# A change to a kernel

A Trainium2 kernel in raw Bass. Each change is traced through the code before it is run; then its result is given, and at the end why.

## The inputs

The reference program's inputs, by name, type and shape:

~~~text
x: float32 [64, 128, 128]
adj: float32 [128, 128]
L0_gnn_Wg0: float32 [128, 128]
L0_gnn_bg0: float32 [128]
L0_gnn_Wg1: float32 [128, 128]
L0_gnn_bg1: float32 [128]
L0_gnn_Wih: float32 [4, 512, 128]
L0_gnn_Whh: float32 [4, 512, 128]
L0_gnn_bih: float32 [4, 512]
L0_gnn_bhh: float32 [4, 512]
L1_gnn_W1: float32 [128, 128]
L1_gnn_b1: float32 [128]
L1_gnn_W2: float32 [128, 128]
L1_gnn_b2: float32 [128]
L2_gnn_W: float32 [3, 128, 128]
L2_gnn_bias: float32 [128]
L3_gnn_Wqkv: float32 [128, 384]
L3_gnn_Wo: float32 [128, 128]
~~~

## The kernel

This version passes the check below. Parts that the changes do not touch are left out, as marked.

~~~python
from contextlib import ExitStack
import concourse.bass as bass
from concourse import mybir
F32 = mybir.dt.float32
ALU = mybir.AluOpType
ACT = mybir.ActivationFunctionType
AX_ = mybir.AxisListType
N = 128
GB = 4
GW = GB * N
SKIPS = 4
PTS = 16
H = N // 2
SEG = 8
REFINE = 2
SWEEPS = 2
LN_EPS = 1e-5
NEG = -1e30
TINY = 1e-30
E2_MIN = 1e-14
CLUSTER = 0.25
GUARD = 1e-24
VECTOR_FROM = (3, 2)
EPS_LAPACK = 2.0 ** -24
def build(nc, x, adj, Wg0, bg0, Wg1, bg1, Wih, Whh, bih, bhh, W1, b1, W2, b2, W3, b3, Wqkv, Wo, out):
    B = x.shape[0]
    G = B // GB
    T = B * N
    with ExitStack() as ctx:
        sbuf = lambda name, shape: ctx.enter_context(nc.sbuf_tensor(name, shape, F32))
        sem = lambda name: ctx.enter_context(nc.semaphore(name))
        bank = [ctx.enter_context(nc.psum_tensor(f"bank{i}", [128, 512], F32)) for i in range(8)]
# ... lines 33 to 37 left out
        nhalf = sbuf("nhalf", [N, GB])
# ... lines 39 to 41 left out
        AQ = sbuf("AQ", [N, 2 * N])
# ... lines 43 to 59 left out
        QFB = sbuf("QFB", [N, 2, N])
        RFB = sbuf("RFB", [N, 2, N])
        gam, onehot, dxs = sbuf("gam", [N, N]), sbuf("onehot", [N, N]), sbuf("dxs", [N, N])
        zdn, zup, zt = sbuf("zdn", [N, N]), sbuf("zup", [N, N]), sbuf("zt", [N, N])
        es = sbuf("es", [N, 64])
        VT, U, UT = sbuf("VT", [N, N]), sbuf("U", [N, N]), sbuf("UT", [N, N])
# ... lines 66 to 71 left out
        b1_col, b2_rep, b3_rep = sbuf("b1_col", [N, 1]), sbuf("b2_rep", [N, N]), sbuf("b3_rep", [N, N])
        NPG = 4 * SKIPS
# ... lines 74 to 87 left out
        NA = ("agg", "lin", "lin1", "mix")
# ... lines 89 to 91 left out
        cmp_read = sem("cmp_read")
        waited = sem("waited")
        aggA = [cell[:, (3 * L + 0) * GW:(3 * L + 1) * GW] for L in range(2)]
        linA = [cell[:, (3 * L + 1) * GW:(3 * L + 2) * GW].rearrange("p (b n) -> p b n", n=N) for L in range(2)]
        lin1A = [cell[:, (3 * L + 2) * GW:(3 * L + 3) * GW].rearrange("p (b n) -> p b n", n=N) for L in range(2)]
        def slots(t, n):
            return [t[:, i * GW:(i + 1) * GW].rearrange("p (b n) -> p b n", n=N) for i in range(n)]
        free = slots(cell, 8) + slots(hprev, 8)
        for t in (gates[0], gates[1]):
            free += slots(t[:, :, :].rearrange("p k w -> p (k w)"), 4)
        for t in (pivots, cmpb):
            free += slots(t[:, :, :].rearrange("p i f -> p (i f)"), 4)
        take = lambda: [free.pop(0) for L in range(2)]
        HS, X1, P0, P1, P2 = (take() for _ in range(5))
        X2, Y0, Y1, Y2, XT, XM, VV, SC, OUTB = (take() for _ in range(9))
        stats = [sbuf(f"stats{L}", [N, GB, 6]) for L in range(2)]
        mv, ve, rstd = ([[sbuf(f"{n}{i}{L}", [N, GB] + w) for L in range(2)] for i in range(4)]
                        for n, w in (("mv", [2]), ("ve", []), ("rstd", [])))
        smax, ssum, srec = ([sbuf(f"{n}{L}", [N, GB]) for L in range(2)] for n in ("smax", "ssum", "srec"))
        NB = ("back", "agg", "lin", "lout", "spec", "split0", "split1", "split2", "mixs", "xT", "qk", "val", "score",
              "attT", "att")
        pB, rB = {n: sem("pB_" + n) for n in NB}, {n: sem("rB_" + n) for n in NB}
        hid_copied, bias3_added, sm_in, sm_max, sm_exp, sm_rec = (sem(n) for n in
            ("hid_copied", "bias3_added", "sm_in", "sm_max", "sm_exp", "sm_rec"))
        LN = [{n: sem(f"ln{i}_{n}") for n in ("in", "stat", "aggr", "ve", "rstd", "out")} for i in range(4)]
        out_stored = [sem("out_stored0"), sem("out_stored1")]
        FUNC = {0: ACT.Sigmoid, 1: ACT.Sigmoid, 2: ACT.Tanh, 3: ACT.Sigmoid}
        ORDER = {3: (0, 2, 3), 4: (0, 2, 1, 3)}
        bank1 = lambda L, k: bank[2 * L + k]
        bank2 = lambda L, k: bank[4 + 2 * L + k]
        byg = lambda b: b[:, :].rearrange("p (b n) -> p b n", n=N)
        def halves(eng, body):
            body(0, True, False, 1)
            body(2, True, True, 2)
            with eng.Fori(4, G - 1, 2) as g:
                body(g, True, True, 0)
            body(G, False, True, 0)
        def windows(p, g, s):
            v4 = hid[:, :].rearrange("p (b t) -> p b t", t=N)[:, :, 0:N // p * p]
            v4 = v4.rearrange("p b (w q) -> p b w q", q=p)
            return v4[:, bass.ds(g * PER[p], PER[p]), :, s]
        def cells(t, p, g, lane):
            W = PER[p] * (N // p)
            return t[:, lane * W:(lane + 1) * W] if p == 1 else t[:, bass.ds(g * W, W)]
        def lstm_cells(eng, by):
            muls = 0
            for p, s, nb, nw, ng, by_, u0, ug, n0 in stages:
                if by_ != by:
                    continue
                n, W = B // nb, nb * nw
                def hidden(g, lane):
                    eng.wait_ge(tanh_done, ug + g + 1)
                    o, tc = gates[lane][:, ng - 1, 0:W], tanhc[lane][:, 0:W]
                    if s < p - 1:
                        dst = cells(hprev, p, g, lane)
                    else:
                        dst = windows(p, g, s)
                        o, tc = (a.rearrange("p (b w) -> p b w", w=nw) for a in (o, tc))
                    eng.sem_inc(waited, 1)
                    eng.tensor_tensor(dst, o, tc, ALU.mult).then_inc(h_done[by], 1)
                def unit(g, first):
                    for lane in range(2):
                        c = cells(cell, p, g + lane, lane)
                        gi, gg, gf = (gates[lane][:, k, 0:W] for k in range(3))
                        eng.wait_ge(gate_read, n0 + (g + lane) * ng + 2)
                        eng.sem_inc(waited, 1)
                        if s == 0:
                            eng.tensor_tensor(c, gi, gg, ALU.mult).then_inc(c_done[by], 1)
                        else:
                            m = muls + 2 * (g + lane)
                            eng.tensor_tensor(gi, gi, gg, ALU.mult).then_inc(c_mul[by], 1)
                            eng.wait_ge(gate_read, n0 + (g + lane) * ng + 3)
                            eng.sem_inc(waited, 1)
                            eng.tensor_tensor(c, gf, c, ALU.mult).then_inc(c_mul[by], 1)
                            eng.wait_ge(c_mul[by], m + 2)
                            eng.sem_inc(waited, 1)
                            eng.tensor_tensor(c, c, gi, ALU.add).then_inc(c_done[by], 1)
                        if not (first and lane == 0):
                            hidden(g + lane - 1, 1 - lane)
                pairs(eng, n, unit)
                hidden(n - 1, 1)
                if s > 0:
                    muls += 2 * n
        def pairs(eng, n, body):
            body(0, True)
            with eng.Fori(2, n - 1, 2) as g:
                body(g, False)
        PER = {1: GB, 2: 2 * GB, 3: 2 * GB, 4: 4 * GB}
        stages, units, ngates = [], [0, 0], 0
        for p in range(1, SKIPS + 1):
            for s in range(p):
                by = int((p, s) >= VECTOR_FROM)
                ng = 3 if s == 0 else 4
                stages.append((p, s, PER[p], N // p, ng, by, units[by], sum(units), ngates))
                units[by] += B // PER[p]
                ngates += ng * (B // PER[p])
        NGATES = ngates
        CMP_AFTER = 6
        const_ready = sem("const_ready")
        e_vec, e_ten, e_pool = sem("e_vec"), sem("e_ten"), sem("e_pool")
        S = {n: sem(n) for n in ("hh_step", "sums_done", "norm_done", "pcol_done", "prep_done", "vrep_done")}
        step_sems = range(S["hh_step"].num, S["vrep_done"].num + 1)
        assert len(step_sems) == len(S)
        S.update({n: sem(n) for n in ("col_ready", "ns_ready", "v_ready", "qrep_done", "q_upd")})
        NSTEP, UNROLL, PAIR_STEPS = N - 2, 7, 14
# ... lines 197 to 201 left out
        S_rq = {n: sem("rq_" + n) for n in ("n2", "rn")}
# ... lines 203 to 209 left out
        out_g = out.rearrange("b t d -> t b d")
        @block.sync
        def _(sp):
            sp.dma_start(adj_sb[:, :], adj).then_inc(ld_adj, 16)
            for dst, src in ((Wg0_sb, Wg0), (Wg1_sb, Wg1), (bg0_row, bg0.unsqueeze(0)), (bg1_row, bg1.unsqueeze(0))):
                sp.dma_start(dst[:, :], src).then_inc(ld_first, 16)
            def load_first(g, first):
                for L in range(2):
                    if not first:
                        sp.wait_ge(pA["agg"], g + L - 1)
                    sp.dma_start(xs[L][:, :, :], x_g[:, bass.ds((g + L) * GB, GB), :]).then_inc(ld_x[L], 16)
            load_first(0, True)
            sp.dma_start(wnat[:, 0:NPG, :], Wih.rearrange("p (g u) i -> u (p g) i", g=4)).then_inc(ld_lstm, 16)
            sp.dma_start(wnat[:, NPG:2 * NPG, :], Whh.rearrange("p (g u) i -> u (p g) i", g=4)).then_inc(ld_lstm, 16)
            sp.dma_start(b_nat[:, 0, :], bih.rearrange("p (g u) -> (p g) u", g=4)).then_inc(ld_lstm, 16)
            sp.dma_start(b_nat[:, 1, :], bhh.rearrange("p (g u) -> (p g) u", g=4)).then_inc(ld_lstm, 16)
            for dst, src in ((W1_sb, W1), (W2_sb, W2), (Wo_sb, Wo)):
                sp.dma_start(dst[:, :], src).then_inc(ld_w, 16)
            sp.dma_start(W3_sb[:, :, :], W3.rearrange("k f o -> f k o")).then_inc(ld_w, 16)
            sp.dma_start(Wqkv_sb[:, :, :], Wqkv.rearrange("c (k d) -> c k d", k=3)).then_inc(ld_w, 16)
            sp.dma_start(b1_col[:, :], b1.unsqueeze(1)).then_inc(ld_w, 16)
            sp.dma_start(b2_rep[:, :], b2.unsqueeze(0).broadcast_to([N, N])).then_inc(ld_w, 16)
            sp.dma_start(b3_rep[:, :], b3.unsqueeze(0).broadcast_to([N, N])).then_inc(ld_w, 16)
            with sp.Fori(2, G - 1, 2) as g:
                load_first(g, False)
            def load_again(g, first):
                for L in range(2):
                    if first:
                        sp.wait_ge(pA["agg"], G)
                    else:
                        sp.wait_ge(LN[0]["in"], g + L - 1)
                    sp.dma_start(xs[L][:, :, :], x_g[:, bass.ds((g + L) * GB, GB), :]).then_inc(ld_x[L], 16)
            pairs(sp, G, load_again)
        @block.scalar
        def _(act):
            act.wait_ge(rows_done, 1)
            act.activation(rows_row[:, :, :], bank[6][0:1, 0:N].unsqueeze(1).broadcast_to([1, GB, N]), ACT.Copy)\
                .then_inc(rows_read, 1)
            def first_layer(g, first):
                for name, k, func in (("agg", 0, ACT.Copy), ("lin", 1, ACT.Relu), ("lin1", 0, ACT.Copy), ("mix", 1, ACT.Relu)):
                    for L in range(2):
                        src = bank[first_bank[2 * L + k]][:, :]
                        dst = {"agg": aggA[L], "lin": linA[L], "lin1": lin1A[L],
                               "mix": hid[:, bass.ds((g + L) * GW, GW)]}[name]
                        if name.startswith("lin"):
                            src = src.rearrange("p (b n) -> p b n", n=N)
                        act.wait_ge(pA[name], g + L + 1)
                        act.activation(dst, src, func).then_inc(rA[name], 1)
            pairs(act, G, first_layer)
            for i in range(8):
                dst = (WihT if i < 4 else WhhT)[:, 4 * (i % 4):4 * (i % 4) + 4, :]
                act.wait_ge(wt_done, i + 1)
                act.activation(dst, bank[first_bank[i % 4]][:, :].rearrange("p (m j) -> p m j", j=N), ACT.Copy)\
                    .then_inc(wt_read, 1)
            act.wait_ge(setup_done, 1)
            act.activation(WqkvT[:, :, :], bank[first_bank[0]][:, 0:3 * N].rearrange("p (m j) -> p m j", j=N), ACT.Copy)\
                .then_inc(setup_read, 1)
            act.wait_ge(setup_done, 2)
            act.activation(b_col[:, :], bank[first_bank[1]][:, 0:NPG], ACT.Copy).then_inc(setup_read, 1)
            act.wait_ge(setup_done, 3)
            act.activation(Wqk[:, :], bank[first_bank[3]][:, 0:N], ACT.Copy).then_inc(setup_read, 1)
            act.activation(Wvo[:, :], bank[first_bank[3]][:, N:2 * N], ACT.Copy).then_inc(setup_read, 1)
            for q, (p, s, nb, nw, ng, by, u0, ug, n0) in enumerate(stages):
                n = B // nb
                def tanh(g, lane):
                    act.wait_ge(c_done[by], u0 + g + 1)
                    act.activation(tanhc[lane][:, 0:nb * nw], cells(cell, p, g, lane), ACT.Tanh).then_inc(tanh_done, 1)
                def unit(g, first):
                    for lane in range(2):
                        if not first:
                            act.wait_ge(h_done[by], u0 + g + lane - 1)
                        elif q > 0:
                            before = stages[q - 1]
                            act.wait_ge(h_done[before[5]], before[6] + B // before[2] + lane - 1)
                        for k, gate in enumerate(ORDER[ng]):
                            act.wait_ge(gate_done, n0 + (g + lane) * ng + k + 1)
                            act.activation(gates[lane][:, k, 0:nb * nw], bank[4 * lane + k][:, 0:nb * nw], FUNC[gate],
                                           bias=b_col[:, 4 * (p - 1) + gate:4 * (p - 1) + gate + 1])\
# ... lines 288 to 292 left out
            def later(g, spectral, attention, first):
                def evac(half, name, dst, k, func=ACT.Copy, **kw):
                    if not (spectral if half == 1 else attention):
                        return
                    for L in range(2):
                        src = byg((bank1 if half == 1 else bank2)(L, k))
                        act.wait_ge(pB[name], g + L + 1 - 2 * (half - 1))
                        act.activation(dst[L], src, func, **kw).then_inc(rB[name], 1)
                evac(2, "split0", Y0, 0)
                evac(2, "split1", Y1, 1)
                evac(2, "split2", Y2, 0)
                evac(1, "agg", P0, 1)
                evac(1, "lin", P1, 0, ACT.Relu, bias=b1_col[:, 0:1])
                evac(2, "xT", XT, 0)
                evac(2, "qk", XM, 1)
                evac(2, "val", VV, 0)
                if attention:
                    for L in range(2):
                        act.wait_ge(sm_max, g + L - 1)
                        for b in range(GB):
                            ins = act.activation(SC[L][:, b, :], SC[L][:, b, :], ACT.Exp, bias=smax[L][:, b:b + 1],
                                                 accum_out=ssum[L][:, b:b + 1])
                        ins.then_inc(sm_exp, 1)
                evac(2, "attT", Y0, 0)
                if attention:
                    for L in range(2):
                        act.wait_ge(LN[3]["out"], g + L - 1)
                        act.dma_start(out_g[:, bass.ds((g + L - 2) * GB, GB), :], OUTB[L]).then_inc(out_stored[L], 16)
            halves(act, later)
            for L in range(2):
                act.wait_ge(out_stored[L], 16 * (G // 2))
        @block.gpsimd
        def _(pool):
            for t in (ident, sub, below, ones):
                pool.memset(t[:, :], 0.0 if t in (ident, sub) else 1.0).then_inc(e_pool, 1)
            pool.memset(masks[:, :, :], 1.0).then_inc(e_pool, 1)
            pool.memset(half[:, :], 0.5).then_inc(e_pool, 1)
            pool.memset(nhalf[:, :], -0.5).then_inc(e_pool, 1)
            pool.iota(iota_f[:, :], pattern=[[1, N]], base=0, channel_multiplier=0,
                      allow_small_or_imprecise_dtypes=True).then_inc(const_ready, 1)
# ... lines 333 to 345 left out
            pool.wait_ge(e_vec, 6)
            pool.tensor_tensor(hs[:, 4:5], hs[:, 3:4], nhalf[:, 0:1], ALU.pow).then_inc(e_pool, 1)
            with pool.Fori(0, NSTEP - UNROLL + 1, UNROLL) as k0:
                for i in range(UNROLL):
                    pool.wait_ge(S["ns_ready"], k0 + i + 1)
                    pool.tensor_tensor(hs[:, 9:10], hs[:, 8:9], half[:, 0:1], ALU.pow).then_inc(S["norm_done"], 1)
            pool.wait_ge(e_vec, 3)
            pool.tensor_tensor(adj3T[:, 0:N], adjT[:, :], ident[:, :], ALU.mult).then_inc(e_pool, 1)
            pool.tensor_tensor(adj3T[:, N:2 * N], adjT[:, :], below[:, :], ALU.mult).then_inc(e_pool, 1)
            pool.wait_ge(e_pool, 10)
            pool.tensor_tensor(adj3T[:, 2 * N:3 * N], adjT[:, :], adj3T[:, 0:N], ALU.subtract).then_inc(e_pool, 1)
            pool.wait_ge(e_pool, 11)
            pool.tensor_tensor(adj3T[:, 2 * N:3 * N], adj3T[:, 2 * N:3 * N], adj3T[:, N:2 * N], ALU.subtract)\
                .then_inc(e_pool, 1)
            pool.affine_select(out=mask[:, :], in_=adj_sb[:, :], compare_op=ALU.is_ge, fill=NEG, base=0,
                               pattern=[[-1, N]], channel_multiplier=1).then_inc(e_pool, 1)
            lstm_cells(pool, 0)
            pool.wait_ge(S_rq["n2"], 1)
            pool.tensor_tensor(es[:, 11:12], es[:, 10:11], nhalf[:, 0:1], ALU.pow).then_inc(S_rq["rn"], 1)
            def later(g, spectral, attention, first):
                def root(i, val):
                    for L in range(2):
                        pool.wait_ge(LN[i]["ve"], val + L)
                        pool.tensor_tensor(rstd[i][L][:, :], ve[i][L][:, :], nhalf[:, 0:GB], ALU.pow)\
                            .then_inc(LN[i]["rstd"], 1)
                if spectral:
                    for L in range(2):
                        if first != 1:
                            pool.wait_ge(pB["back"], g + L - 1)
                            pool.sem_inc(waited, 1)
                        pool.tensor_copy(HS[L], hid[:, bass.ds((g + L) * GW, GW)].rearrange("p (b n) -> p b n", n=N))\
                            .then_inc(hid_copied, 1)
                    root(0, g + 1)
                if attention:
                    for L in range(2):
                        pool.wait_ge(pB["split2"], g + L - 1)
                        pool.tensor_tensor(X2[L], X2[L], b3_rep[:, :].unsqueeze(1).broadcast_to([N, GB, N]), ALU.add)\
                            .then_inc(bias3_added, 1)
                    root(2, g - 1)
                if spectral:
                    root(1, g + 1)
                if attention:
                    root(3, g - 1)
            pool.wait_ge(h_done[1], units[1])
            halves(pool, later)
        @block.tensor
        def _(pe):
            pe.wait_ge(const_ready, 7)
            pe.wait_ge(ld_adj, 16)
# ... lines 395 to 407 left out
            pe.matmul(bank[7][:, 0:N], vwide, AQ[:, N:2 * N], start=True, stop=True).then_inc(S["qrep_done"], 1)
            def first_layer(g, first):
                bk = lambda L, k: bank[first_bank[2 * L + k]]
                cols = lambda b: slice(b * N, (b + 1) * N)
                for L in range(2):
                    pe.wait_ge(ld_x[L], 8 * g + 16)
                    for b in range(GB):
                        mm = pe.matmul(bk(L, 0)[:, cols(b)], xs[L][:, b, :], adjT[:, :], start=True, stop=True)
                        if b == GB - 1:
                            mm.then_inc(pA["agg"], 1)
                        yield
                for L in range(2):
                    pe.wait_ge(rA["agg"], g + L + 1)
                    if first:
                        pe.wait_ge(ld_first, 64)
# ... lines 423 to 499 left out
            def eigenvectors():
                pe.wait_ge(vec_ready, 1)
                pe.transpose(bank[3][:, 0:N], zt[:, :], ident[:, :]).then_inc(e_ten, 1)
                pe.wait_ge(vt_ready, 1)
                pe.matmul(bank[4][:, 0:N], AQ[:, N:2 * N], VT[:, :], start=True, stop=True)
                pe.matmul(bank[5][:, 0:N], VT[:, :], AQ[:, N:2 * N], start=True, stop=True)
                pe.transpose(bank[3][:, N:2 * N], AQ[:, N:2 * N], ident[:, :]).then_inc(e_ten, 1)
                for r in range(REFINE):
                    pe.wait_ge(rf_in, 4 * r + 1)
                    pe.matmul(bank[4][:, 0:N], lap[:, :], U[:, :], start=True, stop=True)
                    pe.matmul(bank[3][:, 0:N], U[:, :], U[:, :], start=True, stop=True).then_inc(rf_AU, 1)
                    pe.wait_ge(rf_in, 4 * r + 2)
                    pe.matmul(bank[5][:, 0:N], U[:, :], AX[:, :], start=True, stop=True).then_inc(rf_B, 1)
                    pe.wait_ge(rf_in, 4 * r + 3)
                    pe.matmul(bank[6][:, 0:N], ones[:, :], deg_row[:, :], start=True, stop=True).then_inc(rf_lam, 1)
                    pe.wait_ge(rf_in, 4 * r + 4)
                    pe.matmul(bank[4][:, 0:N], UT[:, :], E[:, :], start=True, stop=True)
                    pe.matmul(bank[6][:, 0:N], E[:, :], UT[:, :], start=True, stop=True).then_inc(rf_UE, 1)
                pe.wait_ge(rf_in, 4 * REFINE + 1)
                pe.matmul(bank[3][:, 0:N], U[:, :], Qn[:, :], start=True, stop=True).then_inc(e_ten, 1)
                pe.wait_ge(lam_in, 1)
                pe.matmul(bank[2][:, 0:1], ones[:, :], es[:, 20:21], start=True, stop=True).then_inc(lam_out, 1)
                pe.wait_ge(vec_signed, 1)
                pe.transpose(bank[4][:, 0:N], UT[:, :], ident[:, :]).then_inc(e_ten, 1)
            h_base = {}
            for q, (p, s, nb, nw, ng, by, u0, ug, n0) in enumerate(stages):
                n, W = B // nb, nb * nw
                if q > 0 and by != stages[q - 1][5]:
                    pe.wait_ge(gate_read, n0)
                    eigenvectors()
                    pe.wait_ge(eig_done, 1)
                fewer = min(ng, stages[q - 1][4]) if q else ng
                def unit(g, first):
                    for lane in range(2):
                        u = g + lane
# ... lines 535 to 546 left out
                        if s > 0:
                            pe.wait_ge(h_done[stages[q - 1][5]], stages[q - 1][6] + u + 1)
                            for k, gate in enumerate(ORDER[ng]):
                                pe.matmul(out_k[k], WhhT[:, 4 * (p - 1) + gate, :], cells(hprev, p, u, lane),
                                          start=False, stop=True).then_inc(gate_done, 1)
                if p == 1:
                    unit(0, True)
# ... lines 554 to 570 left out
            def later(g, spectral, attention, first):
                one = lambda L: g + L + 1
                two = lambda L: g + L - 1
                def each(half, name, k, lhsT, rhs, waits):
                    if not (spectral if half == 1 else attention):
                        return
                    for L in range(2):
                        for s in waits:
                            pe.wait_ge(s, (one if half == 1 else two)(L))
                        bk = (bank1 if half == 1 else bank2)(L, k)
                        for b in range(GB):
                            o = bk[:, b * N:(b + 1) * N]
                            if rhs is None:
                                mm = pe.transpose(o, lhsT[L][:, b, :], ident[:, :])
                            else:
                                mm = pe.matmul(o, lhsT[L][:, b, :], rhs(L, b), start=True, stop=True)
                        mm.then_inc(pB[name], 1)
                def whole(half, name, k, lhsT, src, waits):
                    if not (spectral if half == 1 else attention):
                        return
                    for L in range(2):
                        for s in waits:
                            pe.wait_ge(s, (one if half == 1 else two)(L))
                        bk = (bank1 if half == 1 else bank2)(L, k)
                        pe.matmul(bk[:, :], lhsT, flat(src[L]), start=True, stop=True).then_inc(pB[name], 1)
                adj_k = lambda k: (lambda L, b: adj3T[:, k * N:(k + 1) * N])
                each(1, "back", 0, HS, None, [hid_copied])
                each(2, "split0", 0, X2, adj_k(0), [LN[1]["out"]])
                each(2, "split1", 1, X2, adj_k(1), [])
                each(2, "split2", 0, X2, adj_k(2), [rB["split0"]])
                each(1, "agg", 1, X1, lambda L, b: U[:, :], [LN[0]["out"]])
                if attention:
                    for L in range(2):
                        pe.wait_ge(rB["split1"], two(L))
                        pe.wait_ge(rB["split2"], two(L))
                        for b in range(GB):
                            for k, Y in enumerate((Y0, Y1, Y2)):
                                mm = pe.matmul(bank2(L, 1)[:, b * N:(b + 1) * N], Y[L][:, b, :], W3_sb[:, k, :],
                                               start=k == 0, stop=k == 2)
                        mm.then_inc(pB["mixs"], 1)
                whole(1, "lin", 0, W1_sb[:, :], P0, [rB["agg"]])
                each(1, "lout", 1, P1, lambda L, b: W2_sb[:, :], [rB["lin"]])
                each(2, "xT", 0, X2, None, [LN[2]["out"]])
                whole(2, "qk", 1, Wqk[:, :], XT, [rB["xT"]])
                each(2, "val", 0, XT, lambda L, b: Wvo[:, :], [])
                each(2, "score", 1, XM, lambda L, b: XT[L][:, b, :], [rB["qk"]])
                whole(1, "spec", 0, UT[:, :], P2, [rB["lout"]])
                each(2, "attT", 0, SC, None, [sm_exp, rB["val"]])
                each(2, "att", 1, Y0, lambda L, b: VV[L][:, b, :], [rB["attT"]])
            halves(pe, later)
        @block.vector
        def _(v):
            n = [0]
            def step(ins):
                n[0] += 1
                ins.then_inc(e_vec, 1)
                v.wait_ge(e_vec, n[0])
            v.wait_ge(const_ready, 7)
# ... lines 629 to 649 left out
            A, QT = AQ[:, 0:N], AQ[:, N:2 * N]
# ... lines 651 to 655 left out
            def at_col(t, k):
                return t[:, bass.ds(k, 1)]
            def masked(k):
                return masks[:, bass.ds(k, 1), :].rearrange("p a b -> p (a b)")
            def update_q(k):
                v.wait_ge(S["qrep_done"], k + 1)
                return v.scalar_tensor_tensor(QT, bank[7][:, 0:N], u1, QT, ALU.mult, ALU.add).then_inc(S["q_upd"], 1)
            def householder(k, i, c):
                def own(ins):
                    nonlocal c
                    c += 1
                    ins.then_inc(S["hh_step"], 1)
                    return c
                at_A = own(update_a2())
# ... lines 670 to 713 left out
            def update_a2():
                return v.scalar_tensor_tensor(A, v_rep[:, :], u2, A, ALU.mult, ALU.add)
# ... lines 716 to 789 left out
                def __init__(self, sem):
                    self.sem, self.c = sem, 0
                def __call__(self, ins):
                    self.c += 1
                    ins.then_inc(self.sem, 1)
                    v.wait_ge(self.sem, self.c)
                def end(self):
                    v.sem_clear(range(self.sem.num, self.sem.num + 1))
# ... lines 798 to 870 left out
            v.scalar_tensor_tensor(gam[:, :], zt[:, :], 1.0, zt[:, :], ALU.mult, ALU.mult,
                                   accum_out=es[:, 10:11]).then_inc(S_rq["n2"], 1)
            v.wait_ge(S_rq["rn"], 1)
            v.tensor_scalar(zt[:, :], zt[:, :], es[:, 11:12], None, ALU.mult).then_inc(vec_ready, 1)
            v.wait_ge(e_ten, 5)
# ... lines 876 to 882 left out
            for r in range(REFINE):
# ... lines 884 to 912 left out
                v.tensor_tensor(U[:, :], U[:, :], bank[4][:, 0:N], ALU.add).then_inc(rf_chain, 1)
                v.tensor_tensor(UT[:, :], UT[:, :], bank[6][:, 0:N], ALU.add).then_inc(rf_chain, 1)
                v.wait_ge(rf_chain, 3 * r + 3)
                v.sem_inc(rf_in, 1)
# ... lines 917 to 939 left out
            step(v.tensor_scalar(es[:, 54:57], es[:, 50:53], es[:, 53:54], None, ALU.is_gt))
            def choose(dst, cond, a, b):
                step(v.tensor_tensor(es[:, 58:59], a, b, ALU.subtract))
                step(v.scalar_tensor_tensor(dst, es[:, 58:59], cond, b, ALU.mult, ALU.add))
# ... lines 944 to 950 left out
            choose(e(36), e(46), e(35), e(34))
            choose(e(37), e(54), e(24), e(36))
            step(v.tensor_scalar(e(37), e(37), -1.0, None, ALU.mult))
            v.tensor_scalar(UT[:, :], UT[:, :], e(37), None, ALU.mult).then_inc(vec_signed, 1)
            v.wait_ge(e_ten, 8)
            v.tensor_copy(U[:, :], bank[4][:, 0:N]).then_inc(eig_done, 1)
            lstm_cells(v, 1)
            def later(g, spectral, attention, first):
                def val(i, L):
                    return g + L + 1 if i < 2 else g + L - 1
                def norm_in(i, L, src):
                    sm = LN[i]
                    v.wait_ge(sm["in"], val(i, L))
                    for b in range(GB):
                        ins = v.bn_stats(stats[L][:, b, :], src[L][:, b, :])
                    ins.then_inc(sm["stat"], 1)
                    v.wait_ge(sm["stat"], val(i, L))
                    v.sem_inc(waited, 1)
                    for b in range(GB):
                        ins = v.bn_aggr(mv[i][L][:, b, :], stats[L][:, b, :])
                    ins.then_inc(sm["aggr"], 1)
                    v.wait_ge(sm["aggr"], val(i, L))
                    v.tensor_scalar(ve[i][L][:, :], mv[i][L][:, :, 1], LN_EPS, None, ALU.add).then_inc(sm["ve"], 1)
                def norm_out(i, src, dst):
                    sm = LN[i]
                    for L in range(2):
                        v.wait_ge(sm["rstd"], val(i, L))
                        for b in range(GB):
                            ins = v.tensor_scalar(dst[L][:, b, :], src[L][:, b, :], mv[i][L][:, b, 0:1],
                                                  rstd[i][L][:, b:b + 1], ALU.subtract, ALU.mult)
                        ins.then_inc(sm["out"], 1)
                if spectral:
                    for L in range(2):
                        v.wait_ge(pB["back"], val(0, L))
                        if first != 1:
                            v.wait_ge(LN[1]["out"], g + L - 1)
                        v.wait_ge(ld_x[L], 16 * (G // 2) + 8 * g + 16)
                        v.tensor_tensor(X1[L], byg(bank1(L, 0)), xs[L][:, :, :], ALU.add).then_inc(LN[0]["in"], 1)
                        norm_in(0, L, X1)
                    norm_out(0, X1, X1)
                if attention:
                    for L in range(2):
                        v.wait_ge(pB["mixs"], val(2, L))
                        v.wait_ge(bias3_added, val(2, L))
                        v.tensor_tensor(X2[L], byg(bank2(L, 1)), X2[L], ALU.add).then_inc(LN[2]["in"], 1)
                        norm_in(2, L, X2)
                    norm_out(2, X2, X2)
                if spectral:
                    for L in range(2):
                        v.wait_ge(pB["lout"], val(1, L))
                        v.tensor_tensor(P2[L], byg(bank1(L, 1)), b2_rep[:, :].unsqueeze(1).broadcast_to([N, GB, N]),
                                        ALU.add).then_inc(rB["lout"], 1)
                if attention:
                    for L in range(2):
                        v.wait_ge(pB["score"], val(2, L))
                        v.scalar_tensor_tensor(SC[L], byg(bank2(L, 1)), N ** -0.5,
                                               mask[:, :].unsqueeze(1).broadcast_to([N, GB, N]),
                                               ALU.mult, ALU.add).then_inc(sm_in, 1)
                        v.wait_ge(sm_in, val(2, L))
                        v.tensor_reduce(smax[L][:, :], SC[L], AX_.X, ALU.max, negate=True).then_inc(sm_max, 1)
                if spectral:
                    for L in range(2):
                        v.wait_ge(pB["spec"], val(1, L))
                        v.tensor_tensor(X1[L], byg(bank1(L, 0)), X1[L], ALU.add).then_inc(LN[1]["in"], 1)
                        norm_in(1, L, X1)
                if attention:
                    for L in range(2):
                        v.wait_ge(sm_exp, val(2, L))
                        v.reciprocal(srec[L][:, :], ssum[L][:, :]).then_inc(sm_rec, 1)
                    for L in range(2):
                        v.wait_ge(pB["att"], val(2, L))
                        v.wait_ge(sm_rec, val(2, L))
                        for b in range(GB):
                            ins = v.scalar_tensor_tensor(X2[L][:, b, :], bank2(L, 1)[:, b * N:(b + 1) * N],
                                                         srec[L][:, b:b + 1], X2[L][:, b, :], ALU.mult, ALU.add)
                        ins.then_inc(LN[3]["in"], 1)
                        norm_in(3, L, X2)
                    if first != 2:
                        for L in range(2):
                            v.wait_ge(out_stored[L], 8 * (g - 2))
                    norm_out(3, X2, OUTB)
                if spectral:
                    if attention:
                        for L in range(2):
                            v.wait_ge(LN[3]["out"], g + L - 1)
                    norm_out(1, X1, X2)
            halves(v, later)
_INS = ['x', 'adj', 'L0_gnn_Wg0', 'L0_gnn_bg0', 'L0_gnn_Wg1', 'L0_gnn_bg1', 'L0_gnn_Wih', 'L0_gnn_Whh', 'L0_gnn_bih',
        'L0_gnn_bhh', 'L1_gnn_W1', 'L1_gnn_b1', 'L1_gnn_W2', 'L1_gnn_b2', 'L2_gnn_W', 'L2_gnn_bias', 'L3_gnn_Wqkv',
        'L3_gnn_Wo']
def kernel(**inputs):
    import numpy as _np
# ... lines 1043 to 1047 left out
    for name in _INS:
        a = _np.ascontiguousarray(inputs[name])
        arrays[f"in_{name}_dram"] = a
        args.append(nc.dram_tensor(f"in_{name}_dram", a.shape, _mybir.dt.from_np(a.dtype), kind="ExternalInput").ap())
    shape = inputs["x"].shape
    args.append(nc.dram_tensor("out_0_dram", shape, _mybir.dt.float32, kind="ExternalOutput").ap())
# ... lines 1054 to 1057 left out
~~~

## The check

Each version is built for the chip and then run in the instruction-level simulator with its race detector on. The run must end, and the outputs must be finite and agree with the reference within bounds. A version can fail by a data race, a semaphore race, a deadlock, NaN or inf, wrong values, a read of memory that it has not written, or a refusal by the build. The simulator fills memory that was never written with NaN and refuses most reads of bytes that still belong to an earlier tile.

## Change 1, to the kernel above

~~~diff
--- before.py
+++ after.py
@@ -20,6 +20,7 @@
 E2_MIN = 1e-14
 CLUSTER = 0.25
 GUARD = 1e-24
+EIGENVECTORS_AT = (3, 2)
 VECTOR_FROM = (3, 2)
 EPS_LAPACK = 2.0 ** -24
 def build(nc, x, adj, Wg0, bg0, Wg1, bg1, Wih, Whh, bih, bhh, W1, b1, W2, b2, W3, b3, Wqkv, Wo, out):
@@ -103,6 +104,7 @@
             free += slots(t[:, :, :].rearrange("p i f -> p (i f)"), 4)
         take = lambda: [free.pop(0) for L in range(2)]
         HS, X1, P0, P1, P2 = (take() for _ in range(5))
+        X3 = take()
         X2, Y0, Y1, Y2, XT, XM, VV, SC, OUTB = (take() for _ in range(9))
         stats = [sbuf(f"stats{L}", [N, GB, 6]) for L in range(2)]
         mv, ve, rstd = ([[sbuf(f"{n}{i}{L}", [N, GB] + w) for L in range(2)] for i in range(4)]
@@ -126,6 +128,7 @@
             with eng.Fori(4, G - 1, 2) as g:
                 body(g, True, True, 0)
             body(G, False, True, 0)
+            body(G + 2, False, False, 0)
         def windows(p, g, s):
             v4 = hid[:, :].rearrange("p (b t) -> p b t", t=N)[:, :, 0:N // p * p]
             v4 = v4.rearrange("p b (w q) -> p b w q", q=p)
@@ -133,12 +136,14 @@
         def cells(t, p, g, lane):
             W = PER[p] * (N // p)
             return t[:, lane * W:(lane + 1) * W] if p == 1 else t[:, bass.ds(g * W, W)]
-        def lstm_cells(eng, by):
+        def lstm_cells(eng, by, normalise):
             muls = 0
             for p, s, nb, nw, ng, by_, u0, ug, n0 in stages:
                 if by_ != by:
                     continue
                 n, W = B // nb, nb * nw
+                if by == 0 and (p, s) == EIGENVECTORS_AT:
+                    normalise()
                 def hidden(g, lane):
                     eng.wait_ge(tanh_done, ug + g + 1)
                     o, tc = gates[lane][:, ng - 1, 0:W], tanhc[lane][:, 0:W]
@@ -186,7 +191,7 @@
                 units[by] += B // PER[p]
                 ngates += ng * (B // PER[p])
         NGATES = ngates
-        CMP_AFTER = 6
+        CMP_AFTER = 14
         const_ready = sem("const_ready")
         e_vec, e_ten, e_pool = sem("e_vec"), sem("e_ten"), sem("e_pool")
         S = {n: sem(n) for n in ("hh_step", "sums_done", "norm_done", "pcol_done", "prep_done", "vrep_done")}
@@ -303,6 +308,10 @@
                 evac(2, "split2", Y2, 0)
                 evac(1, "agg", P0, 1)
                 evac(1, "lin", P1, 0, ACT.Relu, bias=b1_col[:, 0:1])
+                if first == 0:
+                    for L in range(2):
+                        act.wait_ge(LN[3]["out"], g + L - 3)
+                        act.dma_start(out_g[:, bass.ds((g + L - 4) * GB, GB), :], OUTB[L]).then_inc(out_stored[L], 16)
                 evac(2, "xT", XT, 0)
                 evac(2, "qk", XM, 1)
                 evac(2, "val", VV, 0)
@@ -314,13 +323,9 @@
                                                  accum_out=ssum[L][:, b:b + 1])
                         ins.then_inc(sm_exp, 1)
                 evac(2, "attT", Y0, 0)
-                if attention:
-                    for L in range(2):
-                        act.wait_ge(LN[3]["out"], g + L - 1)
-                        act.dma_start(out_g[:, bass.ds((g + L - 2) * GB, GB), :], OUTB[L]).then_inc(out_stored[L], 16)
             halves(act, later)
             for L in range(2):
-                act.wait_ge(out_stored[L], 16 * (G // 2))
+                act.wait_ge(out_stored[L], 16 * (G // 2) + 16)
         @block.gpsimd
         def _(pool):
             for t in (ident, sub, below, ones):
@@ -359,9 +364,12 @@
                 .then_inc(e_pool, 1)
             pool.affine_select(out=mask[:, :], in_=adj_sb[:, :], compare_op=ALU.is_ge, fill=NEG, base=0,
                                pattern=[[-1, N]], channel_multiplier=1).then_inc(e_pool, 1)
-            lstm_cells(pool, 0)
-            pool.wait_ge(S_rq["n2"], 1)
-            pool.tensor_tensor(es[:, 11:12], es[:, 10:11], nhalf[:, 0:1], ALU.pow).then_inc(S_rq["rn"], 1)
+            def normalise():
+                pool.wait_ge(S_rq["n2"], 1)
+                pool.tensor_tensor(es[:, 11:12], es[:, 10:11], nhalf[:, 0:1], ALU.pow).then_inc(S_rq["rn"], 1)
+            lstm_cells(pool, 0, normalise)
+            if EIGENVECTORS_AT >= VECTOR_FROM:
+                normalise()
             def later(g, spectral, attention, first):
                 def root(i, val):
                     for L in range(2):
@@ -375,17 +383,20 @@
                             pool.sem_inc(waited, 1)
                         pool.tensor_copy(HS[L], hid[:, bass.ds((g + L) * GW, GW)].rearrange("p (b n) -> p b n", n=N))\
                             .then_inc(hid_copied, 1)
+                if first == 0:
+                    root(3, g - 3)
+                if spectral:
                     root(0, g + 1)
                 if attention:
                     for L in range(2):
-                        pool.wait_ge(pB["split2"], g + L - 1)
-                        pool.tensor_tensor(X2[L], X2[L], b3_rep[:, :].unsqueeze(1).broadcast_to([N, GB, N]), ALU.add)\
+                        pool.wait_ge(LN[1]["out"], g + L - 1)
+                        if first != 2:
+                            pool.wait_ge(LN[3]["out"], g + L - 3)
+                        pool.tensor_tensor(X2[L], X3[L], b3_rep[:, :].unsqueeze(1).broadcast_to([N, GB, N]), ALU.add)\
                             .then_inc(bias3_added, 1)
                     root(2, g - 1)
                 if spectral:
                     root(1, g + 1)
-                if attention:
-                    root(3, g - 1)
             pool.wait_ge(h_done[1], units[1])
             halves(pool, later)
         @block.tensor
@@ -524,7 +535,7 @@
             h_base = {}
             for q, (p, s, nb, nw, ng, by, u0, ug, n0) in enumerate(stages):
                 n, W = B // nb, nb * nw
-                if q > 0 and by != stages[q - 1][5]:
+                if (p, s) == EIGENVECTORS_AT:
                     pe.wait_ge(gate_read, n0)
                     eigenvectors()
                     pe.wait_ge(eig_done, 1)
@@ -595,10 +606,12 @@
                         pe.matmul(bk[:, :], lhsT, flat(src[L]), start=True, stop=True).then_inc(pB[name], 1)
                 adj_k = lambda k: (lambda L, b: adj3T[:, k * N:(k + 1) * N])
                 each(1, "back", 0, HS, None, [hid_copied])
-                each(2, "split0", 0, X2, adj_k(0), [LN[1]["out"]])
-                each(2, "split1", 1, X2, adj_k(1), [])
-                each(2, "split2", 0, X2, adj_k(2), [rB["split0"]])
-                each(1, "agg", 1, X1, lambda L, b: U[:, :], [LN[0]["out"]])
+                each(2, "split0", 0, X3, adj_k(0), [LN[1]["out"]])
+                if attention and first != 2:
+                    for L in range(2):
+                        pe.wait_ge(LN[3]["in"], g + L - 3)
+                each(2, "split1", 1, X3, adj_k(1), [])
+                each(2, "split2", 0, X3, adj_k(2), [rB["split0"]])
                 if attention:
                     for L in range(2):
                         pe.wait_ge(rB["split1"], two(L))
@@ -608,13 +621,14 @@
                                 mm = pe.matmul(bank2(L, 1)[:, b * N:(b + 1) * N], Y[L][:, b, :], W3_sb[:, k, :],
                                                start=k == 0, stop=k == 2)
                         mm.then_inc(pB["mixs"], 1)
+                each(1, "agg", 1, X1, lambda L, b: U[:, :], [LN[0]["out"]])
                 whole(1, "lin", 0, W1_sb[:, :], P0, [rB["agg"]])
                 each(1, "lout", 1, P1, lambda L, b: W2_sb[:, :], [rB["lin"]])
                 each(2, "xT", 0, X2, None, [LN[2]["out"]])
                 whole(2, "qk", 1, Wqk[:, :], XT, [rB["xT"]])
+                whole(1, "spec", 0, UT[:, :], P2, [rB["lout"]])
                 each(2, "val", 0, XT, lambda L, b: Wvo[:, :], [])
                 each(2, "score", 1, XM, lambda L, b: XT[L][:, b, :], [rB["qk"]])
-                whole(1, "spec", 0, UT[:, :], P2, [rB["lout"]])
                 each(2, "attT", 0, SC, None, [sm_exp, rB["val"]])
                 each(2, "att", 1, Y0, lambda L, b: VV[L][:, b, :], [rB["attT"]])
             halves(pe, later)
@@ -954,27 +968,30 @@
             v.tensor_scalar(UT[:, :], UT[:, :], e(37), None, ALU.mult).then_inc(vec_signed, 1)
             v.wait_ge(e_ten, 8)
             v.tensor_copy(U[:, :], bank[4][:, 0:N]).then_inc(eig_done, 1)
-            lstm_cells(v, 1)
+            lstm_cells(v, 1, None)
             def later(g, spectral, attention, first):
                 def val(i, L):
                     return g + L + 1 if i < 2 else g + L - 1
-                def norm_in(i, L, src):
+                def norm_in(i, src):
                     sm = LN[i]
-                    v.wait_ge(sm["in"], val(i, L))
-                    for b in range(GB):
-                        ins = v.bn_stats(stats[L][:, b, :], src[L][:, b, :])
-                    ins.then_inc(sm["stat"], 1)
-                    v.wait_ge(sm["stat"], val(i, L))
-                    v.sem_inc(waited, 1)
-                    for b in range(GB):
-                        ins = v.bn_aggr(mv[i][L][:, b, :], stats[L][:, b, :])
-                    ins.then_inc(sm["aggr"], 1)
-                    v.wait_ge(sm["aggr"], val(i, L))
-                    v.tensor_scalar(ve[i][L][:, :], mv[i][L][:, :, 1], LN_EPS, None, ALU.add).then_inc(sm["ve"], 1)
-                def norm_out(i, src, dst):
+                    for L in range(2):
+                        v.wait_ge(sm["in"], val(i, L))
+                        for b in range(GB):
+                            ins = v.bn_stats(stats[L][:, b, :], src[L][:, b, :])
+                        ins.then_inc(sm["stat"], 1)
+                    for L in range(2):
+                        v.wait_ge(sm["stat"], val(i, L))
+                        v.sem_inc(waited, 1)
+                        for b in range(GB):
+                            ins = v.bn_aggr(mv[i][L][:, b, :], stats[L][:, b, :])
+                        ins.then_inc(sm["aggr"], 1)
+                    for L in range(2):
+                        v.wait_ge(sm["aggr"], val(i, L))
+                        v.tensor_scalar(ve[i][L][:, :], mv[i][L][:, :, 1], LN_EPS, None, ALU.add).then_inc(sm["ve"], 1)
+                def norm_out(i, src, dst, back=0):
                     sm = LN[i]
                     for L in range(2):
-                        v.wait_ge(sm["rstd"], val(i, L))
+                        v.wait_ge(sm["rstd"], val(i, L) - back)
                         for b in range(GB):
                             ins = v.tensor_scalar(dst[L][:, b, :], src[L][:, b, :], mv[i][L][:, b, 0:1],
                                                   rstd[i][L][:, b:b + 1], ALU.subtract, ALU.mult)
@@ -986,20 +1003,29 @@
                             v.wait_ge(LN[1]["out"], g + L - 1)
                         v.wait_ge(ld_x[L], 16 * (G // 2) + 8 * g + 16)
                         v.tensor_tensor(X1[L], byg(bank1(L, 0)), xs[L][:, :, :], ALU.add).then_inc(LN[0]["in"], 1)
-                        norm_in(0, L, X1)
+                    norm_in(0, X1)
+                if first == 0:
+                    for L in range(2):
+                        v.wait_ge(out_stored[L], 8 * (g - 2))
+                    norm_out(3, X2, OUTB, 2)
+                if spectral:
                     norm_out(0, X1, X1)
                 if attention:
                     for L in range(2):
                         v.wait_ge(pB["mixs"], val(2, L))
                         v.wait_ge(bias3_added, val(2, L))
                         v.tensor_tensor(X2[L], byg(bank2(L, 1)), X2[L], ALU.add).then_inc(LN[2]["in"], 1)
-                        norm_in(2, L, X2)
+                    norm_in(2, X2)
                     norm_out(2, X2, X2)
                 if spectral:
                     for L in range(2):
                         v.wait_ge(pB["lout"], val(1, L))
                         v.tensor_tensor(P2[L], byg(bank1(L, 1)), b2_rep[:, :].unsqueeze(1).broadcast_to([N, GB, N]),
                                         ALU.add).then_inc(rB["lout"], 1)
+                    for L in range(2):
+                        v.wait_ge(pB["spec"], val(1, L))
+                        v.tensor_tensor(X1[L], byg(bank1(L, 0)), X1[L], ALU.add).then_inc(LN[1]["in"], 1)
+                    norm_in(1, X1)
                 if attention:
                     for L in range(2):
                         v.wait_ge(pB["score"], val(2, L))
@@ -1009,10 +1035,7 @@
                         v.wait_ge(sm_in, val(2, L))
                         v.tensor_reduce(smax[L][:, :], SC[L], AX_.X, ALU.max, negate=True).then_inc(sm_max, 1)
                 if spectral:
-                    for L in range(2):
-                        v.wait_ge(pB["spec"], val(1, L))
-                        v.tensor_tensor(X1[L], byg(bank1(L, 0)), X1[L], ALU.add).then_inc(LN[1]["in"], 1)
-                        norm_in(1, L, X1)
+                    norm_out(1, X1, X3)
                 if attention:
                     for L in range(2):
                         v.wait_ge(sm_exp, val(2, L))
@@ -1024,16 +1047,9 @@
                             ins = v.scalar_tensor_tensor(X2[L][:, b, :], bank2(L, 1)[:, b * N:(b + 1) * N],
                                                          srec[L][:, b:b + 1], X2[L][:, b, :], ALU.mult, ALU.add)
                         ins.then_inc(LN[3]["in"], 1)
-                        norm_in(3, L, X2)
-                    if first != 2:
-                        for L in range(2):
-                            v.wait_ge(out_stored[L], 8 * (g - 2))
-                    norm_out(3, X2, OUTB)
-                if spectral:
-                    if attention:
-                        for L in range(2):
-                            v.wait_ge(LN[3]["out"], g + L - 1)
-                    norm_out(1, X1, X2)
+                    norm_in(3, X2)
+            for L in range(2):
+                v.sem_inc(out_stored[L], 16)
             halves(v, later)
 _INS = ['x', 'adj', 'L0_gnn_Wg0', 'L0_gnn_bg0', 'L0_gnn_Wg1', 'L0_gnn_bg1', 'L0_gnn_Wih', 'L0_gnn_Whh', 'L0_gnn_bih',
         'L0_gnn_bhh', 'L1_gnn_W1', 'L1_gnn_b1', 'L1_gnn_W2', 'L1_gnn_b2', 'L2_gnn_W', 'L2_gnn_bias', 'L3_gnn_Wqkv',
~~~

### Trace

1. The hunks, in order.
 - `EIGENVECTORS_AT = (3, 2)` is added.
 - `X3 = take()` shifts every later slot by two.
 - `halves` gains `body(G + 2, False, False, 0)`.
 - `lstm_cells` takes `normalise`.
 - `CMP_AFTER` goes from 6 to 14.
 - On scalar, the store moves after `lin`, one pair late, and the final wait gains 16.
 - On gpsimd, `root(3)` moves one pair late, and `X2` becomes `X3` plus bias under new waits.
 - On tensor, the eigenvector test changes, the splits read `X3`, a wait on `LN[3]["in"]` appears, `agg` follows `mixs`, and `spec` precedes `val`.
 - On vector, `norm_in` runs over both lanes, `norm_out(3)` is delayed, the `spec` add moves up, `norm_out(1)` writes `X3`, and `out_stored` gets `sem_inc` 16.

2. Does the eigenvector position move? The stages run (1,0), (2,0), (2,1), (3,0), (3,1), (3,2), and so on. `by` first changes at (3,2), which is also `EIGENVECTORS_AT`, so tensor calls `eigenvectors()` at the same place. Gpsimd's stages all lie below (3,2), so the call inside the loop never fires; `EIGENVECTORS_AT >= VECTOR_FROM` holds, and `normalise()` runs after `lstm_cells`, as before. Vector's `None` is never called, because `by == 0` is false there.

3. Are there enough slots? `free` has 8+8+4+4+4+4 = 32 and 10+2+18 = 30 are taken. `X3` gets hprev slots 2 and 3, `X2` hprev 4 and 5, `Y0` hprev 6 and 7, `Y1`/`Y2` gates[0], `XT`/`XM` gates[1], `VV`/`SC` pivots, and `OUTB` cmpb slots 0 and 1. The first write of `X3` follows `pB["back"]` and `pB["spec"]`, hence all LSTM matmuls that read hprev. The first write of `X2` follows `LN[1]["out"]`, later still. Gates are rewritten by scalar after `pB["split1"]`. `OUTB` is written at g=4, long after `eig_done`. The uses of cmpb and of `CMP_AFTER` stand in lines left out, so nothing is decided on them.

4. Delayed LayerNorm 3, counts. Attention runs at g=2, 4, ..., G, raising `LN[3]["in"]` and `["ve"]` to g each time. `root(3, g - 3)` and `norm_out(3, X2, OUTB, 2)` run where `first == 0`, so at g=4, ..., G, G+2.
 - At g=4 they wait for 1 and 2; those of `LN[3]["ve"]` are produced at g=2.
 - At g=G+2 they wait for G-1 and G; those of `LN[3]["ve"]` are produced at g=G.
 - The store writes groups g+L-4: 0 and 1 at g=4, and G-2 and G-1 at the end.

 Every group is stored exactly once.

5. `out_stored`. Vector adds 16 before `halves`. At g=4 it waits for 16, which only its own increment can give, since the first store waits for an `LN[3]["out"]` that follows this wait. At g=6 it waits for 32: 16 plus one store. At g=G+2 it waits for 8G: 16 plus the G/2-1 stores of g=4 to G. Scalar's last wait, 16(G/2)+16, is the full total. Could different increments meet one wait? Each value has one composition. The Trainium skill's DMA page asks for a dedicated semaphore that is 0 at its first DMA use; here it stands at 16. All waits include that 16 and stay multiples of 16, so the count itself is sound; a builder objection cannot be read from the printed code.

6. May gpsimd overwrite `X2` too early? It now holds the attention result until `norm_out(3)` of the next pair. Gpsimd waits for `LN[3]["out"]` at g+L-3: at g=4 that is 1 and 2, raised by vector's `norm_out(3)` at g=4. Tensor's `xT` read of the older `X2` lies upstream of that. Vector's later add waits for `bias3_added`. The lifetime is closed on both sides. At g=2 the wait is skipped and no older result exists.

7. `X3`. At g, vector writes it in `norm_out(1, X1, X3)`. At g+2 the readers are the splits and gpsimd's add, each waiting for `LN[1]["out"]` at the earlier pair's count (`split1` and `split2` follow `split0` on tensor). The overwrite at g+2 comes after vector's waits on `pB["mixs"]` and `bias3_added`; `mixs` needs `rB["split1"]` and `rB["split2"]`. So all reads have finished before it.

8. PSUM, second half.
 - `split0` overwrites `attT` in bank2(L,0), which `att` required to be evacuated through `rB["attT"]`.
 - `split1` overwrites `att` in bank2(L,1), read by vector's final add; the new `pe.wait_ge(LN[3]["in"], g + L - 3)` is 1 and 2 at g=4, exactly that add.
 - `mixs` waits for `rB["split1"]`; `qk` follows `LN[2]["out"]`; `val` follows `rB["xT"]` through `qk`; `score` waits for `rB["qk"]`; `att` follows `sm_exp`, hence vector's read of `score`.

 The PSUM page states that matmuls complete in program order, so the tensor side of these chains holds.

9. PSUM, first half. `agg` overwrites the earlier `lout`, released by `rB["lout"]` before `spec`. `lin` overwrites `back`, read before `LN[0]["out"]`. `spec` follows `rB["lout"]`, which is downstream of `rB["lin"]`. Does `back` at g overwrite an unread `spec`? Gpsimd passed `root(1)` at g-2, which needs `LN[1]["ve"]` after the X1 add, before it copied `HS` and raised `hid_copied`. That chain covers both lanes.

10. Can the new order lock? At g=4:
 - gpsimd copies `HS`, does `root(3)` from old data, then `root(0)`;
 - vector does `norm_in(0)`, `norm_out(3)`, `norm_out(0)`, then waits for `mixs`;
 - tensor does `back`, the splits, `mixs`, then `agg`; none before `agg` needs vector's later work at g=4;
 - scalar evacuates the splits, `agg` and `lin`, and its store needs only `norm_out(3)`, already passed;
 - gpsimd's add needs `LN[3]["out"]` and frees vector; `root(2)` then `root(1)` match vector's `norm_in(2)`, `norm_in(1)`;
 - vector's wait on `spec` precedes `score`, and tensor issues `spec` first.

 At G and G+2 only the intended parts run. No cycle appears.

11. Vector read-after-write, which the Vector page says needs a semaphore. `norm_in` waits `in`, `stat` and `aggr` per lane, and `stats[L]` is separate per lane. `norm_out(3)` reads `mv[3]` and `X2`, waited for at g-2. `ve[3]` is rewritten only after `rstd` was awaited. The att add reads `X2` after `pB["score"]`, downstream of `LN[2]["out"]`. These close.

12. Weighing: no printed line yields a fault. The riskiest new access is `split1` into bank2(L,1), closed by `pe.wait_ge(LN[3]["in"], g + L - 3)`. What remains open is the unseen use of `CMP_AFTER` and the preloaded `out_stored`. The forecast is a pass.

Verdict before the run: it passes the check (chance of passing: 83 in 100).

### Result

The version passed the check.

## Why change 1 passed

A near version failed with a data race:

~~~text
PsumBankConflict: PSUM bank conflict (core 0): PE WRITE(bank5) and the earlier DVE READ(bank5) both use PSUM bank 5, partitions 0-31, and nothing orders them: the earlier instruction is DVE instruction #5346 and engine PE is only synchronized with DVE instructions through #5342.
[cut]
~~~

From that version to this one (the hunks that bear on the fault; 10 others are left out):

~~~diff
--- before.py
+++ after.py
@@ -606,7 +608,9 @@
                 each(1, "back", 0, HS, None, [hid_copied])
                 each(2, "split0", 0, X3, adj_k(0), [LN[1]["out"]])
+                if attention and first != 2:
+                    for L in range(2):
+                        pe.wait_ge(LN[3]["in"], g + L - 3)
                 each(2, "split1", 1, X3, adj_k(1), [])
                 each(2, "split2", 0, X3, adj_k(2), [rB["split0"]])
-                each(1, "agg", 1, X1, lambda L, b: U[:, :], [LN[0]["out"]])
                 if attention:
                     for L in range(2):
@@ -1019,15 +1036,9 @@
                         v.tensor_reduce(smax[L][:, :], SC[L], AX_.X, ALU.max, negate=True).then_inc(sm_max, 1)
                 if spectral:
-                    for L in range(2):
-                        v.wait_ge(pB["spec"], val(1, L))
-                        v.tensor_tensor(X1[L], byg(bank1(L, 0)), X1[L], ALU.add).then_inc(LN[1]["in"], 1)
-                        norm_in(1, L, X1)
+                    norm_out(1, X1, X3)
                 if attention:
                     for L in range(2):
                         v.wait_ge(sm_exp, val(2, L))
                         v.reciprocal(srec[L][:, :], ssum[L][:, :]).then_inc(sm_rec, 1)
-                if spectral:
-                    norm_out(1, X1, X3)
-                if attention:
                     for L in range(2):
                         v.wait_ge(pB["att"], val(2, L))
@@ -1037,9 +1048,7 @@
                                                          srec[L][:, b:b + 1], X2[L][:, b, :], ALU.mult, ALU.add)
                         ins.then_inc(LN[3]["in"], 1)
-                        norm_in(3, L, X2)
-                    if first != 2:
-                        for L in range(2):
-                            v.wait_ge(out_stored[L], 8 * (g - 2))
-                    norm_out(3, X2, OUTB)
+                    norm_in(3, X2)
+            for L in range(2):
+                v.sem_inc(out_stored[L], 16)
             halves(v, later)
 _INS = ['x', 'adj', 'L0_gnn_Wg0', 'L0_gnn_bg0', 'L0_gnn_Wg1', 'L0_gnn_bg1', 'L0_gnn_Wih', 'L0_gnn_Whh', 'L0_gnn_bih',
~~~

The version holds because tensor waits for `LN[3]["in"]` before it reuses bank2(L,1).

That bank carries `att`, which vector's final add reads. In the kernel before the change, `norm_out(1, X1, X2)` ran after that add, so the `LN[1]["out"]` wait in front of `split0` covered the read. Change 1 runs `norm_out(1, X1, X3)` ahead of the add, so `LN[1]["out"]` no longer proves that the bank has been read. The added `pe.wait_ge(LN[3]["in"], g + L - 3)` does: at g=4 it asks for 1 and 2, raised by the adds of g=2.

The near version also has `norm_out(1, X1, X3)` before the add, but tensor goes from `split0` straight to `split1`. Its message names bank5, which is bank2(0, 1). The likely pair is `split1` writing and the lane 0 add reading. Four adds lie between the last `norm_out(1)` instruction and the end of lane 0, which fits #5342 and #5346 if waits take no number.

The rule is the PSUM page's: two engines may not touch one bank and quadrant at once, and a different address does not help. The message applies the same rule.

The trace in hindsight. The forecast was right, and by the right cause: step 8 decided it, naming the wait of 1 and 2 at g=4 in front of `split1`, and step 12 ranked that access first. Recounted: 30 of 32 slots taken; `out_stored` waits of 16, 32 and 8G, and a last total of 16(G/2)+16; stores of groups 0 and 1 up to G-2 and G-1.



Step 3 left `CMP_AFTER` open because its use is not printed; the run settles that for the simulator. Step 5's doubt, a DMA semaphore preloaded to 16 although the DMA page wants 0 at first DMA use, was accepted by build and simulator; on a chip it is not run.

To carry over. When a result is released earlier than the last read of a PSUM bank, check whether the next matmul into that bank relied on that result's semaphore, and find a wait on the read itself.
